# A change to a kernel

A Trainium2 kernel in Tile for eight cores. Each change is traced through the code before it is run; then its result is given, and at the end why.

## The inputs

From the reference program:

~~~python
kernel_name = 'mk_vit_tower_postln_d1_tok_img512_r4_294afb'
~~~

The reference program's inputs, by name, type and shape, before any split over the cores:

~~~text
x: bfloat16 [64, 3, 224, 224]
L0_tok_conv_w: bfloat16 [128, 3, 16, 16]
L0_tok_conv_b: bfloat16 [128]
L0_tok_cls_token: bfloat16 [1, 1, 128]
L0_tok_pos_emb: bfloat16 [1, 197, 128]
L0_tok_ln_f: bfloat16 [128]
L0_tok_ln1_0: bfloat16 [128]
L0_tok_qkv_0: bfloat16 [384, 128]
L0_tok_wo_0: bfloat16 [128, 128]
L0_tok_ln2_0: bfloat16 [128]
L0_tok_gate_0: bfloat16 [344, 128]
L0_tok_up_0: bfloat16 [344, 128]
L0_tok_down_0: bfloat16 [128, 344]
L0_tok_ln1_1: bfloat16 [128]
L0_tok_qkv_1: bfloat16 [384, 128]
L0_tok_wo_1: bfloat16 [128, 128]
L0_tok_ln2_1: bfloat16 [128]
L0_tok_gate_1: bfloat16 [344, 128]
L0_tok_up_1: bfloat16 [344, 128]
L0_tok_down_1: bfloat16 [128, 344]
L0_attn_Wq: bfloat16 [8, 16]
L0_attn_Wk: bfloat16 [8, 16]
L0_attn_Wv: bfloat16 [8, 16, 16]
L0_attn_Wm: bfloat16 [128, 128]
L0_ffn_ln_g: bfloat16 [128]
L0_ffn_ln_b: bfloat16 [128]
L0_ffn_w_r: bfloat16 [8, 128]
L0_ffn_b_r: bfloat16 [8]
L0_ffn_W1: bfloat16 [8, 128, 512]
L0_ffn_b1: bfloat16 [8, 512]
L0_ffn_W2: bfloat16 [8, 512, 128]
L0_ffn_b2: bfloat16 [8, 128]
~~~

## The kernel

This version passes the check below.

~~~python
import ml_dtypes
import numpy as np
from concourse import mybir
F32 = mybir.dt.float32
BF = mybir.dt.bfloat16
ALU = mybir.AluOpType
ACTF = mybir.ActivationFunctionType
AX = mybir.AxisListType
NPAIR = 4
T = 198
TP = 2 * T
FT = [(0, 128), (128, 128), (256, 88)]
def input_shard_spec():
    return {"x": (("core_a", "core_b", "hbm"), None, None, None)}
def _bf(a):
    return np.asarray(a, np.float32).astype(ml_dtypes.bfloat16)
def _consts():
    p = np.arange(128)
    h, r = p // 16, p % 16
    bd = (h[:, None] == h[None, :]).astype(np.float32)
    rq = np.isin(r, [0, 1, 2, 3, 4]).astype(np.float32)
    rk = np.isin(r, [0, 1, 2, 5, 6]).astype(np.float32)
    cb = np.concatenate([np.eye(128), np.ones((128, 128)), bd, bd * rq[None], bd * rk[None]], 1)
    cf = np.zeros((128, 16), np.float32)
    cf[:, 0] = (p >= 58) & (p < 127)
    cf[:, 1] = np.isin(r, [5, 6])
    cf[:, 2] = np.where(r <= 2, 0.5, 0) + np.isin(r, [5, 6])
    cf[:, 3] = np.where(np.isin(r, [3, 4]), -0.25, 0)
    cf[:, 4] = np.where(np.isin(r, [2, 4]), -1.0, 0)
    cf[:, 5] = np.isin(r, [3, 4])
    cf[:, 6] = np.isin(r, [0, 1, 2, 3, 4])
    cf[:, 7] = np.where(np.isin(r, [5, 6]), -0.25, 0)
    cf[:, 8] = np.where(np.isin(r, [1, 6]), -1.0, 0)
    cf[:, 9] = h % 2 == 0
    cf[:, 10] = h % 2 == 1
    cf = np.concatenate([cf, np.eye(128), np.full((128, 4), -0.5)], 1).astype(np.float32)
    return _bf(cb), cf
class K:
    def __init__(self, tc, ins, outs):
        self.tc, self.nc, self.outs = tc, tc.nc, [o[:] for o in outs]
        self.ins = {k: v[:] for k, v in ins.items()}
    def setup(self):
        nc, ins = self.nc, self.ins
        W = self.W
        cb, cf = _consts()
        self.cb = W.tile([128, 640], BF, name="cb")
        self.cf = W.tile([128, 148], F32, name="cf")
        nc.sync.dma_start(out=self.cb[:], in_=nc.inline_tensor(cb, "kc_cb")[:])
        nc.sync.dma_start(out=self.cf[:], in_=nc.inline_tensor(cf, "kc_cf")[:])
        self.ident = self.cb[:, 0:128]
        self.ones = self.cb[:, 128:256]
        self.bd = self.cb[:, 256:384]
        self.identf = self.cf[:, 16:144]
        self.nhalf = self.cf[:, 144:148]
        self.xt = []
        cw = W.tile([128, 768], BF, name="cwraw")
        nc.scalar.dma_start(out=cw[:], in_=ins["L0_tok_conv_w"].rearrange("d c p q -> d (c p q)"))
        for pr in range(NPAIR):
            t = W.tile([128, 14, 224], BF, name=f"xt{pr}")
            self.xt.append(t)
            for j in range(2):
                for c in range(3):
                    eng = nc.sync if (j + c) % 2 == 0 else nc.gpsimd
                    eng.dma_start(
                        out=t[64 * j + 16 * c : 64 * j + 16 * c + 16],
                        in_=ins["x"][2 * pr + j, c].rearrange("(h p) w -> p h w", p=16),
                    )
        pe = W.tile([128, 2, 128], BF, name="peraw")
        nc.scalar.dma_start(out=pe[:, 0], in_=ins["L0_tok_pos_emb"][0, 0:128])
        nc.scalar.dma_start(out=pe[0:69, 1], in_=ins["L0_tok_pos_emb"][0, 128:197])
        vec = W.tile([48, 128], BF, name="vecraw")
        nc.vector.memset(vec[:], 0.0)
        nc.scalar.dma_start(out=vec[0:1, :], in_=ins["L0_tok_conv_b"].rearrange("(o d) -> o d", o=1))
        nc.scalar.dma_start(out=vec[1:2, :], in_=ins["L0_tok_cls_token"][0])
        vn = ["L0_tok_ln1_0", "L0_tok_ln2_0", "L0_tok_ln1_1", "L0_tok_ln2_1", "L0_ffn_ln_g", "L0_ffn_ln_b"]
        for i, n in enumerate(vn):
            nc.scalar.dma_start(out=vec[2 + i : 3 + i, :], in_=ins[n].rearrange("(o d) -> o d", o=1))
        nc.scalar.dma_start(out=vec[8:9, :], in_=ins["L0_attn_Wq"].rearrange("h d -> (h d)").rearrange("(o d) -> o d", o=1))
        nc.scalar.dma_start(out=vec[9:10, :], in_=ins["L0_attn_Wk"].rearrange("h d -> (h d)").rearrange("(o d) -> o d", o=1))
        nc.scalar.dma_start(out=vec[16:48, :], in_=ins["L0_ffn_b1"].rearrange("e (f d) -> (e f) d", d=128))
        ps = self.pm([128, 1024], BF)
        nc.tensor.transpose(ps[:, 0:48], vec[:], self.ident[0:48, 0:48])
        self.vec = W.tile([128, 48], F32, name="vec")
        nc.vector.tensor_copy(self.vec[:], ps[:, 0:48])
        cw2 = W.tile([128, 16, 2, 64], BF, name="cw2")
        nc.gpsimd.memset(cw2[:], 0.0)
        for j in range(2):
            nc.vector.tensor_copy(cw2[:, :, j, 0:48], cw[:].rearrange("d (k q) -> d q k", q=16))
        self.cw = W.tile([128, 16, 128], BF, name="cwT")
        for g in range(2):
            ps = self.pm([128, 1024], BF)
            for i in range(8):
                nc.tensor.transpose(ps[:, 128 * i : 128 * i + 128], cw2[:, 8 * g + i].rearrange("d a b -> d (a b)"), self.ident)
            nc.vector.tensor_copy(self.cw[:, 8 * g : 8 * g + 8].rearrange("p a b -> p (a b)"), ps[:])
        ps = self.pm([128, 1024], BF)
        nc.tensor.transpose(ps[:, 0:128], pe[:, 0], self.ident)
        nc.tensor.transpose(ps[:, 128:197], pe[0:69, 1], self.ident[0:69, 0:69])
        self.pos = W.tile([128, T], F32, name="pos")
        nc.vector.tensor_scalar(self.pos[:, 1:197], ps[:, 1:197], self.vec[:, 0:1], None, ALU.add)
        nc.vector.tensor_scalar(self.pos[:, 0:1], ps[:, 0:1], self.vec[:, 1:2], None, ALU.add)
        nc.vector.tensor_copy(self.pos[:, 197:198], self.pos[:, 0:1])
        self.wl = [self.layer_weights(l) for l in range(2)]
        self.va = []
        for i in range(3):
            t = W.tile([128, 2, 2, 8, 17], BF, name=f"va{i}")
            nc.vector.memset(t[:, :, 0, :, 16:17], 1.0)
            nc.vector.tensor_copy(t[:, :, 1, :, 16:17].rearrange("p a h o -> p a (h o)"), self.cf[:, 0:1].unsqueeze(1).to_broadcast([128, 2, 8]))
            self.va.append(t)
        self.nva = 0
        wv = W.tile([128, 16], BF, name="wvraw")
        nc.sync.dma_start(out=wv[:], in_=ins["L0_attn_Wv"].rearrange("h d e -> (h d) e"))
        self.awv = W.tile([128, 128], BF, name="awv")
        nc.vector.tensor_tensor(
            self.awv[:].rearrange("p (h e) -> p h e", e=16),
            self.bd.rearrange("p (h e) -> p h e", e=16),
            wv[:].unsqueeze(1).to_broadcast([128, 8, 16]),
            ALU.mult,
        )
        self.awq = W.tile([128, 128], BF, name="awq")
        self.awk = W.tile([128, 128], BF, name="awk")
        nc.vector.tensor_scalar(self.awq[:], self.cb[:, 384:512], self.vec[:, 8:9], None, ALU.mult)
        nc.vector.tensor_scalar(self.awk[:], self.cb[:, 512:640], self.vec[:, 9:10], None, ALU.mult)
        self.awm = W.tile([128, 128], BF, name="awm")
        nc.sync.dma_start(out=self.awm[:], in_=ins["L0_attn_Wm"])
        lnf = W.tile([128, 128], BF, name="lnf")
        nc.sync.dma_start(out=lnf[:], in_=ins["L0_tok_ln_f"].partition_broadcast(128))
        self.lnf = lnf
        self.w1 = W.tile([128, 8, 512], BF, name="w1")
        nc.sync.dma_start(out=self.w1[:], in_=ins["L0_ffn_W1"].rearrange("e d f -> d e f"))
        self.w2 = W.tile([128, 8, 4, 128], BF, name="w2")
        nc.sync.dma_start(out=self.w2[:], in_=ins["L0_ffn_W2"].rearrange("e (t f) d -> f e t d", f=128))
        wr = W.tile([8, 128], BF, name="wrraw")
        nc.sync.dma_start(out=wr[:], in_=ins["L0_ffn_w_r"])
        ps = self.pm([128, 1024], BF)
        nc.tensor.transpose(ps[:, 0:8], wr[:], self.ident[0:8, 0:8])
        self.wr = W.tile([128, 8], BF, name="wr")
        nc.vector.tensor_copy(self.wr[:], ps[:, 0:8])
        self.br = W.tile([128, 8], BF, name="br")
        nc.sync.dma_start(out=self.br[:], in_=ins["L0_ffn_b_r"].partition_broadcast(128))
        self.b2 = W.tile([128, 128], BF, name="b2")
        for i in range(4):
            nc.sync.dma_start(out=self.b2[32 * i : 32 * i + 8, :], in_=ins["L0_ffn_b2"])
    def layer_weights(self, l):
        nc, ins, W = self.nc, self.ins, self.W
        q = W.tile([128, 3, 128], BF, name=f"qkvraw{l}")
        nc.scalar.dma_start(out=q[:], in_=ins[f"L0_tok_qkv_{l}"].rearrange("(a p) d -> p a d", p=128))
        wo = W.tile([128, 128], BF, name=f"woraw{l}")
        nc.scalar.dma_start(out=wo[:], in_=ins[f"L0_tok_wo_{l}"])
        gu = W.tile([128, 2, 3, 128], BF, name=f"guraw{l}")
        for i, n in enumerate(["gate", "up"]):
            w = ins[f"L0_tok_{n}_{l}"]
            nc.scalar.dma_start(out=gu[:, i, 0:2], in_=w[0:256].rearrange("(a p) d -> p a d", p=128))
            nc.scalar.dma_start(out=gu[0:88, i, 2], in_=w[256:344])
        dn = W.tile([128, 344], BF, name=f"dnraw{l}")
        nc.scalar.dma_start(out=dn[:], in_=ins[f"L0_tok_down_{l}"])
        ln1 = self.vec[:, 2 + 2 * l : 3 + 2 * l]
        ln2 = self.vec[:, 3 + 2 * l : 4 + 2 * l]
        r = {}
        ps = self.pm([128, 1024], BF)
        for i in range(3):
            nc.tensor.transpose(ps[:, 128 * i : 128 * i + 128], q[:, i], self.ident)
        nc.tensor.transpose(ps[:, 384:512], wo[:], self.ident)
        for i in range(3):
            w = FT[i][1]
            nc.tensor.transpose(ps[0:w, 512 + 128 * i : 640 + 128 * i], dn[:, FT[i][0] : FT[i][0] + w], self.ident)
        r["q"] = W.tile([128, 128], BF, name=f"wq{l}")
        r["v"] = W.tile([128, 128], BF, name=f"wv{l}")
        r["ke"] = W.tile([128, 128], BF, name=f"wke{l}")
        r["ko"] = W.tile([128, 128], BF, name=f"wko{l}")
        r["o"] = W.tile([128, 128], BF, name=f"wo{l}")
        r["d"] = W.tile([128, 3, 128], BF, name=f"wd{l}")
        r["gu"] = W.tile([128, 2, 344], BF, name=f"wgu{l}")
        nc.vector.tensor_scalar(r["q"][:], ps[:, 0:128], ln1, None, ALU.mult)
        nc.vector.tensor_scalar(r["v"][:], ps[:, 256:384], ln1, None, ALU.mult)
        for n, o in (("ke", 0), ("ko", 1)):
            nc.gpsimd.memset(r[n][:], 0.0)
            nc.vector.tensor_scalar(
                r[n][:].rearrange("p (h d) -> p h d", d=16)[:, o::2, :],
                ps[:, 128:256].rearrange("p (h d) -> p h d", d=16)[:, o::2, :],
                ln1, None, ALU.mult,
            )
        nc.vector.tensor_copy(r["o"][:], ps[:, 384:512])
        for i in range(3):
            w = FT[i][1]
            nc.vector.tensor_scalar(r["d"][0:w, i], ps[0:w, 512 + 128 * i : 640 + 128 * i], 0.5, None, ALU.mult)
        ps = self.pm([128, 1024], BF)
        for i in range(2):
            for a in range(3):
                w = FT[a][1]
                nc.tensor.transpose(ps[:, 384 * i + 128 * a : 384 * i + 128 * a + w], gu[0:w, i, a], self.ident[0:w, 0:w])
            nc.vector.tensor_scalar(r["gu"][:, i], ps[:, 384 * i : 384 * i + 344], ln2, None, ALU.mult)
        return r
    def pm(self, shape, dt):
        return self.P.tile(shape, dt, tag="m", name="pm")
    def sb(self, shape, dt, tag, bufs=2):
        return self.S.tile(shape, dt, tag=tag, name=tag, bufs=bufs)
    @staticmethod
    def tok(i):
        o = (i // 2) * T + (i % 2) * 70
        return slice(o, o + 128)
    def embed(self, pr):
        nc = self.nc
        x = self.sb([128, TP], F32, f"x{pr}", 1)
        xt = self.xt[pr][:].rearrange("p h (w q) -> p h w q", q=16)
        ps = [self.pm([128, 512], F32) for _ in range(2)]
        for q in range(16):
            for j in range(2):
                sl = slice(64 * j, 64 * j + 48)
                nc.tensor.matmul(ps[j][:, 0:196], lhsT=self.cw[sl, q], rhs=xt[sl, :, :, q], start=(q == 0), stop=(q == 15))
        for j in range(2):
            nc.vector.tensor_tensor(x[:, T * j + 1 : T * j + 197], ps[j][:, 0:196], self.pos[:, 1:197], ALU.add)
            nc.vector.tensor_copy(x[:, T * j : T * j + 198 : 197], self.pos[:, 0:198:197])
        return x
    def rms_cols(self, x):
        nc = self.nc
        sq = self.sb([128, TP], BF, "sq")
        nc.gpsimd.tensor_tensor(sq[:], x[:], x[:], ALU.mult)
        ms = self.pm([128, 512], F32)
        for i in range(4):
            nc.tensor.matmul(ms[:, i : i + 1], lhsT=sq[:, self.tok(i)], rhs=self.ones[:, 0:1], start=True, stop=True)
        ve = self.sb([128, 4], F32, "ve", 4)
        nc.vector.tensor_scalar(ve[:], ms[:, 0:4], 1.0 / 128, 1e-6, ALU.mult, ALU.add)
        r = self.sb([128, 4], F32, "rr", 4)
        nc.gpsimd.tensor_tensor(r[:], ve[:], self.nhalf, ALU.pow)
        return r
    def rmsnorm(self, x):
        nc = self.nc
        r = self.rms_cols(x)
        dg = self.sb([128, 4, 128], BF, "dg")
        nc.vector.tensor_tensor(
            dg[:], self.ident.unsqueeze(1).to_broadcast([128, 4, 128]), r[:].unsqueeze(2).to_broadcast([128, 4, 128]), ALU.mult
        )
        bc = self.pm([128, 512], F32)
        for j in range(2):
            nc.tensor.matmul(bc[:, T * j : T * j + 128], lhsT=self.ones, rhs=dg[:, 2 * j], start=True, stop=True)
            nc.tensor.matmul(bc[:, T * j + 128 : T * j + 198], lhsT=self.ones, rhs=dg[:, 2 * j + 1, 58:128], start=True, stop=True)
        h = self.sb([128, TP], BF, "h")
        nc.vector.tensor_tensor(h[:], x[:], bc[:, 0:TP], ALU.mult)
        return h
    def vaug(self, hT, wv):
        nc = self.nc
        va = self.va[self.nva % 3]
        self.nva += 1
        ps = self.pm([128, 512], F32)
        for i in range(4):
            nc.tensor.matmul(ps[:, 128 * i : 128 * i + 128], lhsT=hT[:, self.tok(i)], rhs=wv, start=True, stop=True)
        pv = ps[:].rearrange("p (a j h d) -> p a j h d", a=2, j=2, d=16)
        for j in range(2):
            for a in range(2):
                if j == 0:
                    nc.vector.tensor_copy(va[:, a, j, :, 0:16], pv[:, a, j])
                else:
                    nc.vector.tensor_scalar(va[:, a, j, :, 0:16], pv[:, a, j], self.cf[:, 0:1], None, ALU.mult)
        return va
    def attention(self, q, ke, ko, va, scale):
        nc = self.nc
        oT = self.sb([128, TP], BF, "oT")
        for im in range(2):
            ptiles = {}
            for par in range(2):
                k = (ke, ko)[par]
                for gp in range(2):
                    s = self.P.tile([128, 2, 512], F32, tag="s", name="s", bufs=2)
                    for j in range(2):
                        for b in range(2):
                            g = 2 * gp + b
                            sl = slice(32 * g, 32 * g + 32)
                            nc.tensor.matmul(
                                s[:, b, T * j : T * j + T], lhsT=k[sl, self.tok(2 * im + j)], rhs=q[sl, T * im : T * im + T],
                                start=True, stop=True,
                            )
                    p = self.sb([128, 2, TP], BF, "p", 8)
                    nc.scalar.activation(p[:], s[:, :, 0:TP], ACTF.Exp, scale=scale)
                    ptiles[par, gp] = p
            o = self.P.tile([128, 512], F32, tag="o", name="o", bufs=1)
            for par in range(2):
                for gp in range(2):
                    p = ptiles[par, gp]
                    for b in range(2):
                        h = 2 * (2 * gp + b) + par
                        for t in range(2):
                            for j in range(2):
                                nc.tensor.matmul(
                                    o[:, (t * 8 + h) * 17 : (t * 8 + h) * 17 + 17],
                                    lhsT=p[:, b, T * j + 70 * t : T * j + 70 * t + 128],
                                    rhs=va[:, im, j, h, :],
                                    start=(j == 0), stop=(j == 1),
                                )
            ov = o[:, 0:272].rearrange("p (a e) -> p a e", e=17)
            rc = self.sb([128, 16], F32, "rc")
            nc.vector.reciprocal(rc[:].unsqueeze(2), ov[:, :, 16:17])
            on = self.sb([128, 16, 16], BF, "on")
            nc.vector.tensor_tensor(on[:], ov[:, :, 0:16], rc[:].unsqueeze(2).to_broadcast([128, 16, 16]), ALU.mult)
            tp = self.pm([128, 1024], BF)
            for t in range(2):
                nc.tensor.transpose(tp[:, 70 * t : 70 * t + 128], on[:, 8 * t : 8 * t + 8].rearrange("p a e -> p (a e)"), self.ident)
            nc.vector.tensor_copy(oT[:, T * im : T * im + T], tp[:, 0:T])
        return oT
    def layer(self, x, w):
        nc = self.nc
        h = self.rmsnorm(x)
        qk = []
        for n in ("q", "ke", "ko"):
            ps = self.pm([128, 512], F32)
            nc.tensor.matmul(ps[:, 0:TP], lhsT=w[n][:], rhs=h[:], start=True, stop=True)
            t = self.sb([128, TP], BF, n)
            nc.scalar.copy(t[:], ps[:, 0:TP])
            qk.append(t)
        va = self.vaug(h, w["v"][:])
        oT = self.attention(*qk, va, 0.25)
        ps = self.pm([128, 512], F32)
        nc.tensor.matmul(ps[:, 0:TP], lhsT=w["o"][:], rhs=oT[:], start=True, stop=True)
        nc.vector.tensor_tensor(x[:], x[:], ps[:, 0:TP], ALU.add)
        h = self.rmsnorm(x)
        a = self.sb([128, 3, TP], BF, "a")
        for i, (f0, fw) in enumerate(FT):
            pg = self.pm([128, 512], F32)
            nc.tensor.matmul(pg[0:fw, 0:TP], lhsT=w["gu"][:, 0, f0 : f0 + fw], rhs=h[:], start=True, stop=True)
            th = self.sb([128, TP], BF, "th")
            nc.scalar.activation(th[0:fw], pg[0:fw, 0:TP], ACTF.Tanh, scale=0.5)
            t1 = self.sb([128, TP], BF, "t1")
            nc.vector.scalar_tensor_tensor(t1[0:fw], th[0:fw], 1.0, pg[0:fw, 0:TP], ALU.add, ALU.mult)
            pu = self.pm([128, 512], F32)
            nc.tensor.matmul(pu[0:fw, 0:TP], lhsT=w["gu"][:, 1, f0 : f0 + fw], rhs=h[:], start=True, stop=True)
            nc.vector.tensor_tensor(a[0:fw, i], t1[0:fw], pu[0:fw, 0:TP], ALU.mult)
        ps = self.pm([128, 512], F32)
        for i, (f0, fw) in enumerate(FT):
            nc.tensor.matmul(ps[:, 0:TP], lhsT=w["d"][0:fw, i], rhs=a[0:fw, i], start=(i == 0), stop=(i == 2))
        nc.vector.tensor_tensor(x[:], x[:], ps[:, 0:TP], ALU.add)
    def ln_stats(self, x4):
        nc = self.nc
        mv = self.sb([128, 4, 2], F32, "mv", 4)
        st = self.sb([128, 4, 6], F32, "st", 4)
        for i in range(4):
            nc.vector.bn_stats(st[:, i], x4[:, i])
        for i in range(4):
            nc.vector.bn_aggr(mv[:, i], st[:, i])
        ve = self.sb([128, 4], F32, "ve", 4)
        nc.vector.tensor_scalar(ve[:].unsqueeze(2), mv[:, :, 1:2], 1e-5, None, ALU.add)
        r = self.sb([128, 4], F32, "lr", 4)
        nc.gpsimd.tensor_tensor(r[:], ve[:], self.nhalf, ALU.pow)
        return mv, r
    def trans4(self, x4):
        nc = self.nc
        tp = self.pm([128, 1024], BF)
        for i in range(4):
            o = self.tok(i).start
            nc.tensor.transpose(tp[:, o : o + 128], x4[:, i], self.ident)
        return tp
    def attn_block(self, pr, x):
        nc = self.nc
        r = self.rms_cols(x)
        ps = self.pm([128, 512], F32)
        for i in range(4):
            nc.tensor.transpose(ps[:, 128 * i : 128 * i + 128], x[:, self.tok(i)], self.identf)
        h0 = self.sb([128, 4, 128], F32, "h0")
        for i in range(4):
            nc.vector.scalar_tensor_tensor(h0[:, i], ps[:, 128 * i : 128 * i + 128], r[:, i : i + 1], self.lnf[:], ALU.mult, ALU.mult)
        mv, rs = self.ln_stats(h0)
        xn = self.sb([128, 4, 128], BF, "xn")
        for i in range(4):
            nc.vector.tensor_scalar(xn[:, i], h0[:, i], mv[:, i, 0:1], rs[:, i : i + 1], ALU.subtract, ALU.mult)
        tp = self.trans4(xn)
        xT = self.sb([128, TP], BF, "h")
        nc.scalar.copy(xT[:], tp[:, 0:TP])
        aug = []
        for w, c in ((self.awq, 1), (self.awk, 5)):
            ps = self.pm([128, 512], F32)
            nc.tensor.matmul(ps[:, 0:TP], lhsT=w[:], rhs=xT[:], start=True, stop=True)
            qs = self.sb([128, TP], F32, "qs")
            nc.scalar.activation(qs[:], ps[:, 0:TP], ACTF.Identity, bias=self.cf[:, c : c + 1])
            v = self.sb([128, TP], F32, "qv")
            nc.vector.tensor_scalar(v[:], qs[:], self.cf[:, c + 2 : c + 3], self.cf[:, c + 1 : c + 2], ALU.mult, ALU.add)
            nc.gpsimd.tensor_tensor(v[:], v[:], qs[:], ALU.mult)
            hi = self.sb([128, TP], BF, "qhi")
            nc.gpsimd.tensor_copy(hi[:], v[:])
            o = self.sb([128, TP], BF, "q" if c == 1 else "kf")
            nc.vector.scalar_tensor_tensor(o[:], hi[:], self.cf[:, c + 3 : c + 4], v[:], ALU.mult, ALU.add)
            aug.append(o)
        ks = []
        for n, c in (("ke", 9), ("ko", 10)):
            t = self.sb([128, TP], BF, n)
            nc.vector.tensor_scalar(t[:], aug[1][:], self.cf[:, c : c + 1], None, ALU.mult)
            ks.append(t)
        va = self.vaug(xT, self.awv[:])
        oT = self.attention(aug[0], ks[0], ks[1], va, 1.0)
        ps = self.pm([128, 512], F32)
        for i in range(4):
            nc.tensor.matmul(ps[:, 128 * i : 128 * i + 128], lhsT=oT[:, self.tok(i)], rhs=self.awm[:], start=True, stop=True)
        u = self.sb([128, 4, 128], F32, "u")
        nc.vector.scalar_tensor_tensor(
            u[:].rearrange("p a b -> p (a b)"), h0[:].rearrange("p a b -> p (a b)"), 2.0, ps[:], ALU.mult, ALU.add
        )
        mv, r1 = self.ln_stats(u)
        t = self.sb([128, 4], F32, "t4", 4)
        nc.vector.tensor_tensor(t[:], r1[:], r1[:], ALU.mult)
        nc.vector.tensor_tensor(t[:].unsqueeze(2), t[:].unsqueeze(2), mv[:, :, 1:2], ALU.mult)
        nc.vector.tensor_scalar(t[:], t[:], 1e-5, None, ALU.add)
        r2 = self.sb([128, 4], F32, "lr", 4)
        nc.gpsimd.tensor_tensor(r2[:], t[:], self.nhalf, ALU.pow)
        h1 = self.sb([128, 4, 128], F32, f"h1_{pr}", 1)
        hn = self.sb([128, 4, 128], BF, "xn")
        for i in range(4):
            nc.vector.tensor_scalar(h1[:, i], u[:, i], mv[:, i, 0:1], r1[:, i : i + 1], ALU.subtract, ALU.mult)
            nc.vector.tensor_scalar(hn[:, i], h1[:, i], r2[:, i : i + 1], None, ALU.mult)
        tp = self.trans4(hn)
        hh = self.sb([128, TP], BF, f"hh{pr}", 1)
        nc.vector.tensor_scalar(hh[:], tp[:, 0:TP], self.vec[:, 6:7], self.vec[:, 7:8], ALU.mult, ALU.add)
        return h1, hh
    def moe(self, pr, h1, hh):
        nc = self.nc
        ps = self.pm([128, 512], F32)
        for i in range(4):
            nc.tensor.matmul(ps[:, 8 * i : 8 * i + 8], lhsT=hh[:, self.tok(i)], rhs=self.wr[:], start=True, stop=True)
        lg = self.sb([128, 4, 8], F32, "lg")
        nc.vector.tensor_tensor(lg[:], ps[:, 0:32].rearrange("p (a e) -> p a e", e=8), self.br[:].unsqueeze(1).to_broadcast([128, 4, 8]), ALU.add)
        mx = self.sb([128, 4, 8], F32, "mx")
        for i in range(4):
            nc.vector.max(mx[:, i], lg[:, i])
        sm = self.sb([128, 4], F32, "sm")
        nc.vector.tensor_tensor(sm[:].unsqueeze(2), mx[:, :, 0:1], mx[:, :, 1:2], ALU.add)
        df = self.sb([128, 4, 8], F32, "df")
        nc.vector.scalar_tensor_tensor(df[:], lg[:], 2.0, sm[:].unsqueeze(2).to_broadcast([128, 4, 8]), ALU.mult, ALU.subtract)
        th = self.sb([128, 4, 8], F32, "gth")
        nc.scalar.activation(th[:], df[:], ACTF.Tanh, scale=0.5)
        mk = self.sb([128, 4, 8], F32, "mk")
        nc.vector.tensor_tensor(mk[:], lg[:], mx[:, :, 1:2].to_broadcast([128, 4, 8]), ALU.is_ge)
        nc.vector.tensor_scalar(th[:], th[:], 0.5, 0.5, ALU.mult, ALU.add)
        gt = self.sb([128, 4, 32], F32, "gt")
        nc.vector.memset(gt[:], 0.0)
        nc.vector.tensor_tensor(gt[:, :, 0:8], th[:], mk[:], ALU.mult)
        gb = self.sb([128, 4, 32], BF, "gb")
        nc.vector.tensor_copy(gb[:], gt[:])
        tp = self.pm([128, 1024], BF)
        nc.tensor.transpose(tp[:, 0:128], gb[:].rearrange("p a b -> p (a b)"), self.ident)
        gT = self.sb([128, 128], BF, "gT")
        nc.vector.tensor_copy(gT[:], tp[:, 0:128])
        acc = self.sb([128, 4, 128], F32, "acc")
        for i in range(4):
            ps = self.pm([128, 512], F32)
            nc.tensor.matmul(ps[:, 0:128], lhsT=gT[32 * i : 32 * i + 8, :], rhs=self.b2[32 * i : 32 * i + 8, :], start=True, stop=True)
            nc.vector.scalar_tensor_tensor(acc[:, i], h1[:, i], 2.0, ps[:, 0:128], ALU.mult, ALU.add)
        for e in range(8):
            hid = self.sb([128, 4, TP], BF, "hid", 3)
            for f2 in range(2):
                s = self.P.tile([128, 2, 512], F32, tag="s", name="s", bufs=2)
                for b in range(2):
                    f = 2 * f2 + b
                    nc.tensor.matmul(s[:, b, 0:TP], lhsT=self.w1[:, e, 128 * f : 128 * f + 128], rhs=hh[:], start=True, stop=True)
                for b in range(2):
                    f = 2 * f2 + b
                    nc.scalar.activation(hid[:, f], s[:, b, 0:TP], ACTF.Gelu, bias=self.vec[:, 16 + 4 * e + f : 17 + 4 * e + f])
            ps = self.pm([128, 512], F32)
            for i in range(4):
                for f in range(4):
                    nc.tensor.matmul(
                        ps[:, 128 * i : 128 * i + 128], lhsT=hid[:, f, self.tok(i)], rhs=self.w2[:, e, f], start=(f == 0), stop=(f == 3)
                    )
            tmp = self.sb([128, 4, 128], F32, "tmp")
            nc.vector.tensor_tensor(
                tmp[:], ps[:].rearrange("p (a b) -> p a b", b=128), gt[:, :, e : e + 1].to_broadcast([128, 4, 128]), ALU.mult
            )
            nc.gpsimd.tensor_tensor(acc[:], acc[:], tmp[:], ALU.add)
        mv, r = self.ln_stats(acc)
        y = self.y[pr]
        for i in range(4):
            nc.vector.tensor_scalar(y[:, i], acc[:, i], mv[:, i, 0:1], r[:, i : i + 1], ALU.subtract, ALU.mult)
        return y
    def run(self):
        tc, nc = self.tc, self.nc
        out = self.outs[0]
        with (
            tc.sbuf_pool(name="W", bufs=1) as self.W,
            tc.sbuf_pool(name="S", bufs=2) as self.S,
            tc.tile_pool(name="P", bufs=3, space=_psum()) as self.P,
        ):
            self.setup()
            self.y = [self.W.tile([128, 4, 128], BF, name=f"y{i}") for i in range(NPAIR)]
            every = [self.W.tile([128, 8, 512], BF, name=f"every{i}") for i in range(NPAIR)]
            xs = [self.embed(p) for p in range(NPAIR)]
            for l in range(2):
                for p in range(NPAIR):
                    self.layer(xs[p], self.wl[l])
            hs = [self.attn_block(p, xs[p]) for p in range(NPAIR)]
            with tc.collective(replica_groups=[list(range(8))], shared_outs=[e[:] for e in every], sems=NPAIR) as cc:
                for p in range(NPAIR):
                    y = self.moe(p, *hs[p])
                    inc = cc.remote_dma_broadcast_einops(
                        every[p][:], y[:].rearrange("p a b -> p (a b)"), remote_sem=cc.sems[p], repeat="R p f -> S p R f"
                    )
                    cc.wait_inc(cc.sems[p], inc, acquire=[every[p][:]])
                    ev = every[p][:].rearrange("p r (i t d) -> p r i t d", i=2, t=2)
                    ov = out.rearrange("(r q) t d -> q t r d", r=8)
                    for i in range(2):
                        b = 2 * p + i
                        nc.sync.dma_start(out=ov[b, 0:128], in_=ev[:, :, i, 0])
                        nc.sync.dma_start(out=ov[b, 128:197], in_=ev[58:127, :, i, 1])
def _psum():
    import concourse.bass as bass
    return bass.MemoryType.PSUM
def kernel(tc, ins, outs):
    K(tc, ins, outs).run()
~~~

## The check

Each version is built for the chip and then run in the instruction-level simulator with its race detector on. The run must end, and the outputs must be finite and agree with the reference within bounds. A version can fail by a data race, a semaphore race, a deadlock, NaN or inf, wrong values, a read of memory that it has not written, or a refusal by the build. The simulator fills memory that was never written with NaN and refuses most reads of bytes that still belong to an earlier tile. Tile gives a tile its slot at its first write; tiles of one tag take their slots in the order in which the code first writes them, while other ready work may be reordered; a deadlock over slots is found when the kernel is built. The race detector takes semaphore waits and drains, with what follows from them, as order. Queue order serves between TensorE's matmuls and transposes, except in the row-tile case below; on another engine it does not order a compute instruction's write after an earlier compute instruction's read, whatever the distance. It also counts as data races, when nothing orders them, two engines on one PSUM bank and 32-partition quadrant, reads included; two matmuls from different row tiles of one tiling mode into one bank and quadrant; and two Pool instructions in which different Q7 cores both read or both write the same 16 partitions, the cores being counted from each operand's start partition. A wait on an engine's compute instruction covers its earlier compute instructions. Most reads of SBUF or PSUM bytes last written under another tensor's name are refused, padding included.

## Change 1, to the kernel above

~~~diff
--- before.py
+++ after.py
@@ -52,19 +52,11 @@
         self.bd = self.cb[:, 256:384]
         self.identf = self.cf[:, 16:144]
         self.nhalf = self.cf[:, 144:148]
-        self.xt = []
+        self.xt = {}
         cw = W.tile([128, 768], BF, name="cwraw")
         nc.scalar.dma_start(out=cw[:], in_=ins["L0_tok_conv_w"].rearrange("d c p q -> d (c p q)"))
-        for pr in range(NPAIR):
-            t = W.tile([128, 14, 224], BF, name=f"xt{pr}")
-            self.xt.append(t)
-            for j in range(2):
-                for c in range(3):
-                    eng = nc.sync if (j + c) % 2 == 0 else nc.gpsimd
-                    eng.dma_start(
-                        out=t[64 * j + 16 * c : 64 * j + 16 * c + 16],
-                        in_=ins["x"][2 * pr + j, c].rearrange("(h p) w -> p h w", p=16),
-                    )
+        self.load_x(0)
+        self.load_x(1)
         pe = W.tile([128, 2, 128], BF, name="peraw")
         nc.scalar.dma_start(out=pe[:, 0], in_=ins["L0_tok_pos_emb"][0, 0:128])
         nc.scalar.dma_start(out=pe[0:69, 1], in_=ins["L0_tok_pos_emb"][0, 128:197])
@@ -82,7 +74,7 @@
         nc.tensor.transpose(ps[:, 0:48], vec[:], self.ident[0:48, 0:48])
         self.vec = W.tile([128, 48], F32, name="vec")
         nc.vector.tensor_copy(self.vec[:], ps[:, 0:48])
-        cw2 = W.tile([128, 16, 2, 64], BF, name="cw2")
+        cw2 = self.sb([128, 16, 2, 64], BF, "hid", 2)
         nc.gpsimd.memset(cw2[:], 0.0)
         for j in range(2):
             nc.vector.tensor_copy(cw2[:, :, j, 0:48], cw[:].rearrange("d (k q) -> d q k", q=16))
@@ -101,12 +93,15 @@
         nc.vector.tensor_copy(self.pos[:, 197:198], self.pos[:, 0:1])
         self.wl = [self.layer_weights(l) for l in range(2)]
         self.va = []
-        for i in range(3):
+        for i in range(4):
             t = W.tile([128, 2, 2, 8, 17], BF, name=f"va{i}")
             nc.vector.memset(t[:, :, 0, :, 16:17], 1.0)
             nc.vector.tensor_copy(t[:, :, 1, :, 16:17].rearrange("p a h o -> p a (h o)"), self.cf[:, 0:1].unsqueeze(1).to_broadcast([128, 2, 8]))
             self.va.append(t)
         self.nva = 0
+        self.m4 = W.tile([128, 4], F32, name="m4")
+        nc.vector.memset(self.m4[:], 1.0)
+        nc.vector.tensor_copy(self.m4[:, 1:4:2], self.cf[:, 0:1].to_broadcast([128, 2]))
         wv = W.tile([128, 16], BF, name="wvraw")
         nc.sync.dma_start(out=wv[:], in_=ins["L0_attn_Wv"].rearrange("h d e -> (h d) e"))
         self.awv = W.tile([128, 128], BF, name="awv")
@@ -125,6 +120,8 @@
         lnf = W.tile([128, 128], BF, name="lnf")
         nc.sync.dma_start(out=lnf[:], in_=ins["L0_tok_ln_f"].partition_broadcast(128))
         self.lnf = lnf
+    def setup_experts(self):
+        nc, ins, W = self.nc, self.ins, self.W
         self.w1 = W.tile([128, 8, 512], BF, name="w1")
         nc.sync.dma_start(out=self.w1[:], in_=ins["L0_ffn_W1"].rearrange("e d f -> d e f"))
         self.w2 = W.tile([128, 8, 4, 128], BF, name="w2")
@@ -140,6 +137,17 @@
         self.b2 = W.tile([128, 128], BF, name="b2")
         for i in range(4):
             nc.sync.dma_start(out=self.b2[32 * i : 32 * i + 8, :], in_=ins["L0_ffn_b2"])
+    def load_x(self, pr):
+        nc, ins = self.nc, self.ins
+        t = self.sb([128, 14, 224], BF, "xt", 2)
+        self.xt[pr] = t
+        for j in range(2):
+            for c in range(3):
+                eng = nc.sync if (j + c) % 2 == 0 else nc.gpsimd
+                eng.dma_start(
+                    out=t[64 * j + 16 * c : 64 * j + 16 * c + 16],
+                    in_=ins["x"][2 * pr + j, c].rearrange("(h p) w -> p h w", p=16),
+                )
     def layer_weights(self, l):
         nc, ins, W = self.nc, self.ins, self.W
         q = W.tile([128, 3, 128], BF, name=f"qkvraw{l}")
@@ -215,6 +223,7 @@
         nc = self.nc
         sq = self.sb([128, TP], BF, "sq")
         nc.gpsimd.tensor_tensor(sq[:], x[:], x[:], ALU.mult)
+        yield
         ms = self.pm([128, 512], F32)
         for i in range(4):
             nc.tensor.matmul(ms[:, i : i + 1], lhsT=sq[:, self.tok(i)], rhs=self.ones[:, 0:1], start=True, stop=True)
@@ -222,39 +231,40 @@
         nc.vector.tensor_scalar(ve[:], ms[:, 0:4], 1.0 / 128, 1e-6, ALU.mult, ALU.add)
         r = self.sb([128, 4], F32, "rr", 4)
         nc.gpsimd.tensor_tensor(r[:], ve[:], self.nhalf, ALU.pow)
+        yield
         return r
     def rmsnorm(self, x):
         nc = self.nc
-        r = self.rms_cols(x)
+        r = yield from self.rms_cols(x)
         dg = self.sb([128, 4, 128], BF, "dg")
-        nc.vector.tensor_tensor(
-            dg[:], self.ident.unsqueeze(1).to_broadcast([128, 4, 128]), r[:].unsqueeze(2).to_broadcast([128, 4, 128]), ALU.mult
-        )
+        for i in range(4):
+            nc.gpsimd.tensor_scalar(dg[:, i], self.ident, r[:, i : i + 1], 1.0, ALU.mult, ALU.mult)
+        yield
         bc = self.pm([128, 512], F32)
         for j in range(2):
             nc.tensor.matmul(bc[:, T * j : T * j + 128], lhsT=self.ones, rhs=dg[:, 2 * j], start=True, stop=True)
             nc.tensor.matmul(bc[:, T * j + 128 : T * j + 198], lhsT=self.ones, rhs=dg[:, 2 * j + 1, 58:128], start=True, stop=True)
         h = self.sb([128, TP], BF, "h")
         nc.vector.tensor_tensor(h[:], x[:], bc[:, 0:TP], ALU.mult)
+        yield
         return h
     def vaug(self, hT, wv):
         nc = self.nc
-        va = self.va[self.nva % 3]
+        va = self.va[self.nva % 4]
         self.nva += 1
         ps = self.pm([128, 512], F32)
         for i in range(4):
             nc.tensor.matmul(ps[:, 128 * i : 128 * i + 128], lhsT=hT[:, self.tok(i)], rhs=wv, start=True, stop=True)
-        pv = ps[:].rearrange("p (a j h d) -> p a j h d", a=2, j=2, d=16)
-        for j in range(2):
-            for a in range(2):
-                if j == 0:
-                    nc.vector.tensor_copy(va[:, a, j, :, 0:16], pv[:, a, j])
-                else:
-                    nc.vector.tensor_scalar(va[:, a, j, :, 0:16], pv[:, a, j], self.cf[:, 0:1], None, ALU.mult)
+        nc.vector.tensor_tensor(
+            va[:].rearrange("p a j h e -> p (a j) h e")[:, :, :, 0:16],
+            ps[:].rearrange("p (a h d) -> p a h d", a=4, d=16),
+            self.m4[:].unsqueeze(2).unsqueeze(3).to_broadcast([128, 4, 8, 16]),
+            ALU.mult,
+        )
         return va
     def attention(self, q, ke, ko, va, scale):
         nc = self.nc
-        oT = self.sb([128, TP], BF, "oT")
+        oT = self.sb([128, TP], BF, "oT", 3)
         for im in range(2):
             ptiles = {}
             for par in range(2):
@@ -272,6 +282,7 @@
                     p = self.sb([128, 2, TP], BF, "p", 8)
                     nc.scalar.activation(p[:], s[:, :, 0:TP], ACTF.Exp, scale=scale)
                     ptiles[par, gp] = p
+                    yield
             o = self.P.tile([128, 512], F32, tag="o", name="o", bufs=1)
             for par in range(2):
                 for gp in range(2):
@@ -286,6 +297,7 @@
                                     rhs=va[:, im, j, h, :],
                                     start=(j == 0), stop=(j == 1),
                                 )
+                    yield
             ov = o[:, 0:272].rearrange("p (a e) -> p a e", e=17)
             rc = self.sb([128, 16], F32, "rc")
             nc.vector.reciprocal(rc[:].unsqueeze(2), ov[:, :, 16:17])
@@ -295,50 +307,64 @@
             for t in range(2):
                 nc.tensor.transpose(tp[:, 70 * t : 70 * t + 128], on[:, 8 * t : 8 * t + 8].rearrange("p a e -> p (a e)"), self.ident)
             nc.vector.tensor_copy(oT[:, T * im : T * im + T], tp[:, 0:T])
+            yield
         return oT
-    def layer(self, x, w):
-        nc = self.nc
-        h = self.rmsnorm(x)
+    def qkv(self, x, w):
+        nc = self.nc
+        h = yield from self.rmsnorm(x)
         qk = []
         for n in ("q", "ke", "ko"):
             ps = self.pm([128, 512], F32)
             nc.tensor.matmul(ps[:, 0:TP], lhsT=w[n][:], rhs=h[:], start=True, stop=True)
-            t = self.sb([128, TP], BF, n)
+            t = self.sb([128, TP], BF, n, 3)
             nc.scalar.copy(t[:], ps[:, 0:TP])
             qk.append(t)
+            yield
         va = self.vaug(h, w["v"][:])
-        oT = self.attention(*qk, va, 0.25)
+        yield
+        return (*qk, va)
+    def g1(self, x, w, oT):
+        nc = self.nc
         ps = self.pm([128, 512], F32)
         nc.tensor.matmul(ps[:, 0:TP], lhsT=w["o"][:], rhs=oT[:], start=True, stop=True)
         nc.vector.tensor_tensor(x[:], x[:], ps[:, 0:TP], ALU.add)
-        h = self.rmsnorm(x)
-        a = self.sb([128, 3, TP], BF, "a")
+        yield
+        h = yield from self.rmsnorm(x)
+        a = self.sb([128, 3, TP], BF, "a", 3)
         for i, (f0, fw) in enumerate(FT):
             pg = self.pm([128, 512], F32)
             nc.tensor.matmul(pg[0:fw, 0:TP], lhsT=w["gu"][:, 0, f0 : f0 + fw], rhs=h[:], start=True, stop=True)
-            th = self.sb([128, TP], BF, "th")
+            th = self.sb([128, TP], BF, "th", 3)
             nc.scalar.activation(th[0:fw], pg[0:fw, 0:TP], ACTF.Tanh, scale=0.5)
-            t1 = self.sb([128, TP], BF, "t1")
+            t1 = self.sb([128, TP], BF, "t1", 3)
             nc.vector.scalar_tensor_tensor(t1[0:fw], th[0:fw], 1.0, pg[0:fw, 0:TP], ALU.add, ALU.mult)
+            yield
             pu = self.pm([128, 512], F32)
             nc.tensor.matmul(pu[0:fw, 0:TP], lhsT=w["gu"][:, 1, f0 : f0 + fw], rhs=h[:], start=True, stop=True)
             nc.vector.tensor_tensor(a[0:fw, i], t1[0:fw], pu[0:fw, 0:TP], ALU.mult)
+            yield
+        return a
+    def g2(self, x, w, a):
+        nc = self.nc
         ps = self.pm([128, 512], F32)
         for i, (f0, fw) in enumerate(FT):
             nc.tensor.matmul(ps[:, 0:TP], lhsT=w["d"][0:fw, i], rhs=a[0:fw, i], start=(i == 0), stop=(i == 2))
         nc.vector.tensor_tensor(x[:], x[:], ps[:, 0:TP], ALU.add)
+        yield
     def ln_stats(self, x4):
         nc = self.nc
         mv = self.sb([128, 4, 2], F32, "mv", 4)
         st = self.sb([128, 4, 6], F32, "st", 4)
         for i in range(4):
             nc.vector.bn_stats(st[:, i], x4[:, i])
+        yield
         for i in range(4):
             nc.vector.bn_aggr(mv[:, i], st[:, i])
         ve = self.sb([128, 4], F32, "ve", 4)
         nc.vector.tensor_scalar(ve[:].unsqueeze(2), mv[:, :, 1:2], 1e-5, None, ALU.add)
         r = self.sb([128, 4], F32, "lr", 4)
         nc.gpsimd.tensor_tensor(r[:], ve[:], self.nhalf, ALU.pow)
+        yield
         return mv, r
     def trans4(self, x4):
         nc = self.nc
@@ -347,22 +373,25 @@
             o = self.tok(i).start
             nc.tensor.transpose(tp[:, o : o + 128], x4[:, i], self.ident)
         return tp
-    def attn_block(self, pr, x):
-        nc = self.nc
-        r = self.rms_cols(x)
+    def pre2(self, pr, x):
+        nc = self.nc
+        r = yield from self.rms_cols(x)
         ps = self.pm([128, 512], F32)
         for i in range(4):
             nc.tensor.transpose(ps[:, 128 * i : 128 * i + 128], x[:, self.tok(i)], self.identf)
-        h0 = self.sb([128, 4, 128], F32, "h0")
+        h0 = self.sb([128, 4, 128], F32, f"h0_{pr}", 1)
         for i in range(4):
             nc.vector.scalar_tensor_tensor(h0[:, i], ps[:, 128 * i : 128 * i + 128], r[:, i : i + 1], self.lnf[:], ALU.mult, ALU.mult)
-        mv, rs = self.ln_stats(h0)
+        yield
+        mv, rs = yield from self.ln_stats(h0)
         xn = self.sb([128, 4, 128], BF, "xn")
         for i in range(4):
             nc.vector.tensor_scalar(xn[:, i], h0[:, i], mv[:, i, 0:1], rs[:, i : i + 1], ALU.subtract, ALU.mult)
+        yield
         tp = self.trans4(xn)
         xT = self.sb([128, TP], BF, "h")
         nc.scalar.copy(xT[:], tp[:, 0:TP])
+        yield
         aug = []
         for w, c in ((self.awq, 1), (self.awk, 5)):
             ps = self.pm([128, 512], F32)
@@ -374,16 +403,20 @@
             nc.gpsimd.tensor_tensor(v[:], v[:], qs[:], ALU.mult)
             hi = self.sb([128, TP], BF, "qhi")
             nc.gpsimd.tensor_copy(hi[:], v[:])
-            o = self.sb([128, TP], BF, "q" if c == 1 else "kf")
+            o = self.sb([128, TP], BF, "q" if c == 1 else "kf", 3)
             nc.vector.scalar_tensor_tensor(o[:], hi[:], self.cf[:, c + 3 : c + 4], v[:], ALU.mult, ALU.add)
             aug.append(o)
+            yield
         ks = []
         for n, c in (("ke", 9), ("ko", 10)):
-            t = self.sb([128, TP], BF, n)
+            t = self.sb([128, TP], BF, n, 3)
             nc.vector.tensor_scalar(t[:], aug[1][:], self.cf[:, c : c + 1], None, ALU.mult)
             ks.append(t)
         va = self.vaug(xT, self.awv[:])
-        oT = self.attention(aug[0], ks[0], ks[1], va, 1.0)
+        yield
+        return h0, (aug[0], ks[0], ks[1], va)
+    def post2(self, pr, h0, oT):
+        nc = self.nc
         ps = self.pm([128, 512], F32)
         for i in range(4):
             nc.tensor.matmul(ps[:, 128 * i : 128 * i + 128], lhsT=oT[:, self.tok(i)], rhs=self.awm[:], start=True, stop=True)
@@ -391,23 +424,26 @@
         nc.vector.scalar_tensor_tensor(
             u[:].rearrange("p a b -> p (a b)"), h0[:].rearrange("p a b -> p (a b)"), 2.0, ps[:], ALU.mult, ALU.add
         )
-        mv, r1 = self.ln_stats(u)
+        yield
+        mv, r1 = yield from self.ln_stats(u)
         t = self.sb([128, 4], F32, "t4", 4)
         nc.vector.tensor_tensor(t[:], r1[:], r1[:], ALU.mult)
         nc.vector.tensor_tensor(t[:].unsqueeze(2), t[:].unsqueeze(2), mv[:, :, 1:2], ALU.mult)
         nc.vector.tensor_scalar(t[:], t[:], 1e-5, None, ALU.add)
         r2 = self.sb([128, 4], F32, "lr", 4)
         nc.gpsimd.tensor_tensor(r2[:], t[:], self.nhalf, ALU.pow)
+        yield
         h1 = self.sb([128, 4, 128], F32, f"h1_{pr}", 1)
         hn = self.sb([128, 4, 128], BF, "xn")
         for i in range(4):
             nc.vector.tensor_scalar(h1[:, i], u[:, i], mv[:, i, 0:1], r1[:, i : i + 1], ALU.subtract, ALU.mult)
             nc.vector.tensor_scalar(hn[:, i], h1[:, i], r2[:, i : i + 1], None, ALU.mult)
+        yield
         tp = self.trans4(hn)
         hh = self.sb([128, TP], BF, f"hh{pr}", 1)
         nc.vector.tensor_scalar(hh[:], tp[:, 0:TP], self.vec[:, 6:7], self.vec[:, 7:8], ALU.mult, ALU.add)
         return h1, hh
-    def moe(self, pr, h1, hh):
+    def gates(self, pr, h1, hh):
         nc = self.nc
         ps = self.pm([128, 512], F32)
         for i in range(4):
@@ -426,7 +462,7 @@
         mk = self.sb([128, 4, 8], F32, "mk")
         nc.vector.tensor_tensor(mk[:], lg[:], mx[:, :, 1:2].to_broadcast([128, 4, 8]), ALU.is_ge)
         nc.vector.tensor_scalar(th[:], th[:], 0.5, 0.5, ALU.mult, ALU.add)
-        gt = self.sb([128, 4, 32], F32, "gt")
+        gt = self.sb([128, 4, 32], F32, f"gt{pr}", 1)
         nc.vector.memset(gt[:], 0.0)
         nc.vector.tensor_tensor(gt[:, :, 0:8], th[:], mk[:], ALU.mult)
         gb = self.sb([128, 4, 32], BF, "gb")
@@ -435,37 +471,43 @@
         nc.tensor.transpose(tp[:, 0:128], gb[:].rearrange("p a b -> p (a b)"), self.ident)
         gT = self.sb([128, 128], BF, "gT")
         nc.vector.tensor_copy(gT[:], tp[:, 0:128])
-        acc = self.sb([128, 4, 128], F32, "acc")
+        acc = self.sb([128, 4, 128], F32, f"acc{pr}", 1)
         for i in range(4):
             ps = self.pm([128, 512], F32)
             nc.tensor.matmul(ps[:, 0:128], lhsT=gT[32 * i : 32 * i + 8, :], rhs=self.b2[32 * i : 32 * i + 8, :], start=True, stop=True)
             nc.vector.scalar_tensor_tensor(acc[:, i], h1[:, i], 2.0, ps[:, 0:128], ALU.mult, ALU.add)
+        return gt, acc
+    def experts(self, prs, hs):
+        nc = self.nc
         for e in range(8):
-            hid = self.sb([128, 4, TP], BF, "hid", 3)
-            for f2 in range(2):
+            hid = self.sb([128, 4, 2, TP], BF, "hid", 2)
+            for f in range(4):
                 s = self.P.tile([128, 2, 512], F32, tag="s", name="s", bufs=2)
-                for b in range(2):
-                    f = 2 * f2 + b
-                    nc.tensor.matmul(s[:, b, 0:TP], lhsT=self.w1[:, e, 128 * f : 128 * f + 128], rhs=hh[:], start=True, stop=True)
-                for b in range(2):
-                    f = 2 * f2 + b
-                    nc.scalar.activation(hid[:, f], s[:, b, 0:TP], ACTF.Gelu, bias=self.vec[:, 16 + 4 * e + f : 17 + 4 * e + f])
-            ps = self.pm([128, 512], F32)
-            for i in range(4):
-                for f in range(4):
-                    nc.tensor.matmul(
-                        ps[:, 128 * i : 128 * i + 128], lhsT=hid[:, f, self.tok(i)], rhs=self.w2[:, e, f], start=(f == 0), stop=(f == 3)
-                    )
-            tmp = self.sb([128, 4, 128], F32, "tmp")
-            nc.vector.tensor_tensor(
-                tmp[:], ps[:].rearrange("p (a b) -> p a b", b=128), gt[:, :, e : e + 1].to_broadcast([128, 4, 128]), ALU.mult
-            )
-            nc.gpsimd.tensor_tensor(acc[:], acc[:], tmp[:], ALU.add)
-        mv, r = self.ln_stats(acc)
+                for b, p in enumerate(prs):
+                    nc.tensor.matmul(s[:, b, 0:TP], lhsT=self.w1[:, e, 128 * f : 128 * f + 128], rhs=hs[p][1][:], start=True, stop=True)
+                nc.scalar.activation(hid[:, f], s[:, :, 0:TP], ACTF.Gelu, bias=self.vec[:, 16 + 4 * e + f : 17 + 4 * e + f])
+                yield
+            for b, p in enumerate(prs):
+                gt, acc = hs[p][2:]
+                ps = self.pm([128, 512], F32)
+                for i in range(4):
+                    for f in range(4):
+                        nc.tensor.matmul(
+                            ps[:, 128 * i : 128 * i + 128], lhsT=hid[:, f, b, self.tok(i)], rhs=self.w2[:, e, f], start=(f == 0), stop=(f == 3)
+                        )
+                    yield
+                tmp = self.sb([128, 4, 128], F32, "tmp", 3)
+                nc.vector.tensor_tensor(
+                    tmp[:], ps[:].rearrange("p (a b) -> p a b", b=128), gt[:, :, e : e + 1].to_broadcast([128, 4, 128]), ALU.mult
+                )
+                nc.gpsimd.tensor_tensor(acc[:], acc[:], tmp[:], ALU.add)
+                yield
+    def final(self, pr, acc):
+        nc = self.nc
+        mv, r = yield from self.ln_stats(acc)
         y = self.y[pr]
         for i in range(4):
             nc.vector.tensor_scalar(y[:, i], acc[:, i], mv[:, i, 0:1], r[:, i : i + 1], ALU.subtract, ALU.mult)
-        return y
     def run(self):
         tc, nc = self.tc, self.nc
         out = self.outs[0]
@@ -477,14 +519,11 @@
             self.setup()
             self.y = [self.W.tile([128, 4, 128], BF, name=f"y{i}") for i in range(NPAIR)]
             every = [self.W.tile([128, 8, 512], BF, name=f"every{i}") for i in range(NPAIR)]
-            xs = [self.embed(p) for p in range(NPAIR)]
-            for l in range(2):
-                for p in range(NPAIR):
-                    self.layer(xs[p], self.wl[l])
-            hs = [self.attn_block(p, xs[p]) for p in range(NPAIR)]
+            self.pipeline()
+            hs = self.hs
             with tc.collective(replica_groups=[list(range(8))], shared_outs=[e[:] for e in every], sems=NPAIR) as cc:
-                for p in range(NPAIR):
-                    y = self.moe(p, *hs[p])
+                def send(p):
+                    y = self.y[p]
                     inc = cc.remote_dma_broadcast_einops(
                         every[p][:], y[:].rearrange("p a b -> p (a b)"), remote_sem=cc.sems[p], repeat="R p f -> S p R f"
                     )
@@ -494,7 +533,64 @@
                     for i in range(2):
                         b = 2 * p + i
                         nc.sync.dma_start(out=ov[b, 0:128], in_=ev[:, :, i, 0])
-                        nc.sync.dma_start(out=ov[b, 128:197], in_=ev[58:127, :, i, 1])
+                        nc.scalar.dma_start(out=ov[b, 128:197], in_=ev[58:127, :, i, 1])
+                for prs in ((0, 1), (2, 3)):
+                    drain([self.experts(prs, hs)])
+                    drain([self.final(p, hs[p][3]) for p in prs])
+                    for p in prs:
+                        send(p)
+    def pipeline(self):
+        self.xs, self.st, self.hs = {}, {}, {}
+        n = 3 * NPAIR
+        def pre(p):
+            if p >= 2:
+                self.load_x(p)
+            self.xs[p] = self.embed(p)
+            yield
+            self.st[0, p] = yield from self.qkv(self.xs[p], self.wl[0])
+        def stA(k):
+            l, p = divmod(k, NPAIR)
+            self.st[l, p, "o"] = yield from self.attention(*self.st[l, p], 0.25 if l < 2 else 1.0)
+        def stG1(k):
+            l, p = divmod(k, NPAIR)
+            oT = self.st[l, p, "o"]
+            if l < 2:
+                self.st[l, p, "a"] = yield from self.g1(self.xs[p], self.wl[l], oT)
+            else:
+                self.hs[p] = yield from self.post2(p, self.st[p, "h0"], oT)
+        def stG2(k):
+            l, p = divmod(k, NPAIR)
+            if l < 2:
+                yield from self.g2(self.xs[p], self.wl[l], self.st[l, p, "a"])
+                if l == 0:
+                    self.st[1, p] = yield from self.qkv(self.xs[p], self.wl[1])
+                else:
+                    self.st[p, "h0"], self.st[2, p] = yield from self.pre2(p, self.xs[p])
+            else:
+                self.hs[p] = (*self.hs[p], *self.gates(p, *self.hs[p]))
+                yield
+        drain([pre(0)])
+        for k in range(n + 2):
+            gs = []
+            if k == 2:
+                self.setup_experts()
+            if k < n:
+                gs.append(stA(k))
+            if k + 1 < NPAIR:
+                gs.append(pre(k + 1))
+            if 0 <= k - 1 < n:
+                gs.append(stG1(k - 1))
+            if 0 <= k - 2 < n:
+                gs.append(stG2(k - 2))
+            drain(gs)
+def drain(gs):
+    gs = list(gs)
+    while gs:
+        for g in list(gs):
+            try:
+                next(g)
+            except StopIteration:
+                gs.remove(g)
 def _psum():
     import concourse.bass as bass
     return bass.MemoryType.PSUM
~~~

### Trace

1. The hunks, in order.
- `self.xt` becomes a dict. `load_x(pr)` takes tag "xt" with 2 slots in place of four W tiles.
- `cw2` moves from W to tag "hid", 2 slots.
- `va` grows to four tiles, and `m4` [128,4] fp32 is new.
- `setup_experts` splits w1, w2, wr, br and b2 off and is called at k == 2.
- `rms_cols`, `rmsnorm`, `attention` and `ln_stats` become generators. `dg` is written by four Pool `tensor_scalar` instructions.
- `vaug` becomes one `tensor_tensor` with `m4`.
- `layer` splits into `qkv`, `g1` and `g2`; `attn_block` into `pre2` and `post2`; `moe` into `gates`, `experts` and `final`.
- q, ke, ko, kf, oT, a, th, t1 and tmp get 3 slots. h0, gt and acc get one tag per pair. sq, dg and h stay at the default of 2.
- `experts` works on two pairs at a time. Half of the output stores move to the scalar queue.
- `pipeline` and `drain` interleave the generators round robin.

2. Is there space? Padded to 32 bytes, W holds: cb 1280, cf 608, cwraw 1536, peraw 512, vecraw 256, vec 192, cwT 4096, pos 800, layer weights 2 × 6688 = 13376, va 4352, m4 32, wvraw 32, the five 256-byte tiles 1280, w1 and w2 16384, wr/br/b2 group 576, y 4096, every 32768. The sum is 82176.
S holds: xt 12544, hid 12672, x 6400, sq 1600, ve and rr 256, dg 2048, h 1600, q/ke/ko/kf 9600, oT 2400, p 12800, rc and on 1152, a 7200, th and t1 4800, mv/st/lr 640, h0 8192, xn 2048, qs/qv/qhi 8000, u 4096, t4 128, h1 8192, hh 3200, gate scratch 1344, gt 2048, gb and gT 1024, acc 8192, tmp 6144. The sum is 128320.
Together that is 210496 bytes. "SBUF" in the Trainium skill puts the usable size at about 208 KiB, or 212992. It fits, with about 2,300 bytes over.

3. PSUM: tag "m" has 3 banks, "s" has 2 × 2 and "o" has 1, which makes 8. This is unchanged.

4. Are the new operands legal? `dg[:, i]` is written by Pool from `self.ident` and `r[:, i : i + 1]`, all in SBUF. The `vaug` multiply takes `ps` (one PSUM input) and `m4` (SBUF). The Trainium skill's "PSUM" page allows one PSUM tensor input per Vector instruction. In `va`, strides a = 272 and j = 136 merge to "(a j)", so both sides are [128,4,8,16]. The Gelu reads `s[:, :, 0:TP]` as [128,2,396] and writes `hid[:, f]` of the same shape. All hold.

5. Does `m4` carry the right mask? It is 1 at columns 0 and 2, and `cf[:, 0:1]` at 1 and 3. The merged index is 2a + j, so j = 1 is masked. The old branch did the same arithmetic.

6. Unwritten bytes: embed reads `xt[sl, ...]` with sl = 64j .. 64j+48, which `load_x` fills with three 16-row DMAs. `cw2` is memset in full and then partly overwritten before its transposes. Slot reuse of "xt": load 2 comes at k = 1, after embed(0) at `drain([pre(0)])`. No gap appears.

7. `va` reuse: in round 2, `stA(2)` reads one tile, and vaug calls come from `pre(3)` (call index 3) and `stG2(0)` (index 4, so tile 0). Tile 0 was read by attention(0) in round 0. Clear.

8. Now the slots under round robin. Round k = 1 has `stA(1)`, `pre(2)` and `stG1(0)`. Tag "h" is written by pre and G1, which is two tiles on two slots. Nothing blocks.

9. Round k = 2 has `gs = [stA(2), pre(3), stG1(1), stG2(0)]`, as `k + 1 < NPAIR` gives 3 < 4 and `0 <= k - 2` gives 0. The work of each up to each yield is:
- turn 1: pre does load and embed; G1 does the "o" projection and x add; G2 does `g2`.
- turn 2: each writes "sq".
- turn 3: each writes `ms`, ve, r.
- turn 4: each writes "dg".
- turn 5: each writes `bc`, then "h".
- turn 6: pre takes an "m" tile for q; G1 for pg0; G2 for q.
- turn 7: pre for ke; G1 for pu0; G2 for ke.
- turn 8: pre for ko. Turn 9: pre's `vaug`, the last read of its h. G1's last read of h is pu2, at turn 11.
The three run in lockstep, since `g2` ends with a yield and `qkv` begins in the next turn.

10. Question: do three "sq" on two slots jam? The third needs the first released, which takes `ms` of pre(3). That "m" tile is the first of turn 3 and depends on no later sq. It proceeds. "dg" is alike: `bc` of pre(3) is the first "m" tile of turn 5 and reads only pre's dg. Both tags drain.

11. Question: does the third "h" jam? The allocations are h_pre, h_G1, h_G2, from `h = self.sb([128, TP], BF, "h")` with `bufs=2`. h_G2 is first written by `nc.vector.tensor_tensor(h[:], x[:], bc[:, 0:TP], ALU.mult)` at turn 5. It needs h_pre or h_G1 released. h_pre is released only after ke (turn 7), ko (turn 8) and vaug (turn 9) of pre(3), and each of these first writes a new "m" tile.

12. The order of "m" first writes is: turn 5 bc_pre, bc_G1, bc_G2; turn 6 q_pre, pg0_G1, q_G2; turn 7 ke_pre and on. q_G2 is written by `nc.tensor.matmul(ps[:, 0:TP], lhsT=w[n][:], rhs=h[:], ...)` with h = h_G2. So q_G2 waits for h_G2, h_G2 waits for the release of h_pre, the release waits for ke_pre, and ke_pre must be first written after q_G2 because both carry tag "m". This closes a cycle.

13. Can the other slot break it? h_G1 needs pu0 at turn 7 through pu2 at turn 11, all "m" tiles behind q_G2 too. `stA(2)` frees no h. Reordering other ready work does not help, since every path to a release passes an "m" tile queued after q_G2. A larger count of free "m" slots would not matter either, as the order alone forms the cycle.

14. Remaining places, briefly. `experts` holds one hid while the next is filled, on two slots. The two `ps` tiles per expert follow in order. In the sends, `wait_inc` per pair uses its own `cc.sems[p]`. No earlier refusal shows.

15. Weighing: the space sum is near its limit but fits, and operands and values hold up. The one certain fault is the h/m cycle in round k = 2, present on every schedule that keeps tag order. The forecast is a slot deadlock found when the kernel is built, before any simulation.

Verdict before the run: it deadlocks (chance of passing: 8 in 100).

### Result

The version deadlocked.

~~~text
concourse.bass_interp.DeadlockException: Deadlock detected!
Tile h_1055 (needed by I-1056, InstTensorTensor from kernel.py::248) is waiting for a slot of tag 'h' (without tag= or offset=, a tile's tag is its name) of pool 'S' (bufs=2); all of that tag's slots are held by h_1041, h_1048.
If the tiles on a line above must be live at the same time, raise bufs= for their tag or give some of them another tag.
Core 0, ins I-1077, InstMatmult from kernel.py::318 deadlocked waiting for instruction I-1056, InstTensorTensor from kernel.py::248 to complete in instruction I-1077
Core 0, ins I-1079, InstTensorCopy from kernel.py::320 deadlocked waiting for instruction I-1077, InstMatmult from kernel.py::318 to complete in instruction I-1079
Core 0, ins I-1089, InstMatmult from kernel.py::318 deadlocked waiting for instruction I-1077, InstMatmult from kernel.py::318 to start in instruction I-1089
Core 0, ins I-1091, InstTensorCopy from kernel.py::320 deadlocked waiting for instruction I-1089, InstMatmult from kernel.py::318 to complete in instruction I-1091
Core 0, ins I-1093, InstMatmult from kernel.py::343 deadlocked waiting for instruction I-1089, InstMatmult from kernel.py::318 to start in instruction I-1093
Core 0, ins I-1094, InstTensorTensor from kernel.py::344 deadlocked waiting for instruction I-1093, InstMatmult from kernel.py::343 to complete in instruction I-1094
Core 0, ins I-1094, InstTensorTensor from kernel.py::344 deadlocked waiting for instruction I-1089, InstMatmult from kernel.py::318 to start in instruction I-1094
Core 0, ins I-1096, InstMatmult from kernel.py::318 deadlocked waiting for instruction I-1056, InstTensorTensor from kernel.py::248 to complete in instruction I-1096
Core 0, ins I-1096, InstMatmult from kernel.py::318 deadlocked waiting for instructi
~~~

## Trying a fix

Step 12 found this cycle: h_1055 is the h of stG2(0) in round k = 2, and h_1041 and h_1048, those of pre(3) and g1(1), hold both slots. A third slot breaks it; the cut message names no other tag.

~~~diff
--- before.py
+++ after.py
@@ -245,5 +245,5 @@
             nc.tensor.matmul(bc[:, T * j : T * j + 128], lhsT=self.ones, rhs=dg[:, 2 * j], start=True, stop=True)
             nc.tensor.matmul(bc[:, T * j + 128 : T * j + 198], lhsT=self.ones, rhs=dg[:, 2 * j + 1, 58:128], start=True, stop=True)
-        h = self.sb([128, TP], BF, "h")
+        h = self.sb([128, TP], BF, "h", 3)
         nc.vector.tensor_tensor(h[:], x[:], bc[:, 0:TP], ALU.mult)
         yield
@@ -390,5 +390,5 @@
         yield
         tp = self.trans4(xn)
-        xT = self.sb([128, TP], BF, "h")
+        xT = self.sb([128, TP], BF, "h", 3)
         nc.scalar.copy(xT[:], tp[:, 0:TP])
         yield
~~~

Three slots hold the three h tiles of round 2, and later rounds need at most two. The q, ke and ko tags keep exactly three live tiles, and sq and dg drain early. The slot adds 800 bytes, so the total becomes 211296 of about 208 KiB. The remaining risks are that thin margin and a later fault in the experts or sends that the build has not yet reached; both look small. Chance of passing: 83 in 100.

The patched version passed the check.

The passing build and run confirm that a third slot cures the slot deadlock. The later rounds, experts and sends passed too; no chip ran it. Nothing of the change is given up and no order is added; the price is 800 bytes, leaving about 1,500. In the forecast, q, ke and ko "keep exactly three live tiles" only in rounds 2 to 9; rounds 0 and 10, for instance, have two.

## Why change 1 failed

The rule that decides the case comes from the check's description: tiles of one tag are first written in the order in which the code writes them, so a tile that waits for its data also holds back every later first write of its tag.

Before the change, `layer` ran to its end for one pair before the next pair began. Every reader of an h therefore stood in the code ahead of the first write of the next h, and two slots were enough.

On a chip. The build stops while the instructions are being ordered, so no program exists and nothing reaches a chip.

The trace in hindsight. Steps 12 and 13 decided it, and they hold. The turn counts of step 9 recount right (q 6, ke 7, ko 8, vaug 9, pu2 11). So do the sums of step 2: 82176 + 128320 = 210496, leaving about 2,300 bytes. Step 10 cleared "sq" and "dg" at two slots, and the patched version, which leaves both at two, bears that out. Its run also bears out step 14 on the experts and sends, which the deadlock had kept from being tested. No step rested on left-out lines.

To carry over. When generators are interleaved round robin, count for each round how many tiles of one tag are alive in the same turn. If that exceeds its slots, check whether every release needs some first write that stands in the code after a first write of the same tag that itself waits, directly or through other tiles, for the blocked tile. The tag may be another one, as "m" is here, or the blocked tag itself.
